# A change to a kernel

A Trainium2 kernel in raw Bass. Each change is traced through the code before it is run; then its result is given, and at the end why.

## The inputs

The reference program's inputs, by name, type and shape:

~~~text
x: float32 [8, 128, 512]
ctx_4096: float32 [8, 128, 512]
pos_BxS2: int32 [8, 128]
mask_BxSxS2_ik0: int32 [8, 128, 128]
mask_1x1xSxS2_ff0: float32 [1, 1, 128, 128]
mask_SxS2_bk0: bool [128, 128]
g_xattn: float32 [4]
g_ffn: float32 [4]
L0_xattn_Wq: float32 [512, 4096]
L0_xattn_Wk: float32 [512, 1024]
L0_xattn_Wv: float32 [512, 1024]
L0_xattn_Wo: float32 [4096, 512]
L0_ffn_base_W: float32 [512, 512]
L0_ffn_gate_W: float32 [28, 512]
L0_ffn_lora_A: float32 [28, 8, 512]
L0_ffn_lora_B: float32 [28, 512, 8]
L1_xattn_q_proj_w: float32 [4096, 512]
L1_xattn_k_proj_w: float32 [1024, 512]
L1_xattn_v_proj_w: float32 [1024, 512]
L1_xattn_o_proj_w: float32 [512, 4096]
L1_xattn_q_norm_w: float32 [128]
L1_xattn_k_norm_w: float32 [128]
L1_ffn_qweight: int32 [512, 512]
L1_ffn_scales: float32 [8192, 1]
L1_ffn_zeros: float32 [8192, 1]
L1_ffn_bias: float32 [512]
L2_xattn_w_q: float32 [512, 512]
L2_xattn_w_k: float32 [128, 512]
L2_xattn_w_v: float32 [128, 512]
L2_xattn_w_out: float32 [512, 512]
L2_ffn_gate_w: float32 [16, 512]
L2_ffn_w_gate_up: float32 [16, 256, 512]
L2_ffn_w_down: float32 [16, 512, 128]
L2_ffn_shared_w_gate_up: float32 [1024, 512]
L2_ffn_shared_w_down: float32 [512, 512]
L3_xattn_Wq: float32 [4096, 512]
L3_xattn_Wk: float32 [1024, 512]
L3_xattn_Wv: float32 [1024, 512]
L3_xattn_Wo: float32 [512, 4096]
L3_xattn_q_norm_w: float32 [128]
L3_xattn_k_norm_w: float32 [128]
L3_ffn_gate_w: float32 [8, 512]
L3_ffn_gate_b: float32 [8]
L3_ffn_expert_w: float32 [8, 512, 512]
L3_ffn_expert_b: float32 [8, 512]
~~~

## The kernel

This version passes the check below. Parts that the changes do not touch are left out, as marked.

~~~python
from collections import defaultdict
from contextlib import ExitStack
import numpy as np
import concourse.bass as bass
from concourse import mybir
F32 = mybir.dt.float32
F32R = mybir.dt.float32r
I32 = mybir.dt.int32
U8 = mybir.dt.uint8
BF16 = mybir.dt.bfloat16
ALU = mybir.AluOpType
ACT = mybir.ActivationFunctionType
AX = mybir.AxisListType.X
P = 128
NB = 8
T = NB * P
D = 512
CH = D // P
G = 8
R = 4
HG = R * P
# ... lines 22 to 29 left out
E2, SHARED_TILES = 16, 4
E3 = 8
TOP2 = 2
TILES2 = TOP2 * T // P + E2 - 1
TILES3 = T // P + E3 - 1
CLEAR = 512
BATCHES = ((0, 6), (6, NB))
# ... lines 37 to 41 left out
LO_ROW = 32
HL = E0 * RANK
# ... lines 44 to 49 left out
SCALE = float(P) ** -0.5
BLOCK = 32
BLOCKS = P // BLOCK
# ... lines 53 to 58 stand in the diff
        self.sem, self.by, self.made, self.numbers, self.counting = sem, by, 0, {}, True
    def of(self, key):
        return self.sem, self.by * (self.numbers.get(key, 0) if self.counting else self.numbers[key])
    def now(self, key):
        self.made += 1
        if self.counting:
            self.numbers[key] = self.made
        assert self.numbers[key] == self.made, key
        return self.sem, self.by
# ... lines 68 to 73 left out
class Schedule:
# ... lines 75 to 77 left out
        self.plan, self.landing, self.asked = [], [], 0
# ... lines 79 to 81 left out
        self.order = []
        self.first, self.units, self.five, self.tables = {}, {}, {}, {}
# ... lines 84 to 88 left out
    def at(self, i, order, name, *args, needs=(), frees=()):
        self.events[i].append((order, len(self.events[i]), name, args, needs, frees))
    def need(self, rows, i, order, kind="float"):
        numbers = [self.asked + m for m in range(len(rows))]
        self.asked += len(rows)
        self.plan.extend((i, order, n, half, kind, row) for n, row in zip(numbers, rows)
                         for half in range(2 if kind in ("float", "quantised") else 1))
        return numbers
    def norm(self, i, stage, b, late=False):
# ... lines 98 to 109 left out
    def attention(self, layer, first, base):
        lag = 6
        units = [(g, b) for g in range(G) for b in range(NB)]
        self.first[layer], self.units[layer] = first, units
        for u, (g, b) in enumerate(units):
# ... lines 115 to 124 left out
                    needs=[five[2], self.ctx[b]])
            self.at(i, 45 if ahead else 70, "project", layer, u, needs=five[0:2],
# ... lines 127 to 150 stand in the diff
    def small_heads(self, first, base):
        self.first[2] = first
# ... lines 153 to 190 left out
        low = self.need([base], done_at[0] + 1, 72)
# ... lines 192 to 212 left out
        first = done_at[-1] + 3
# ... lines 214 to 264 left out
    def ffn3(self, done_at, _):
# ... lines 266 to 274 left out
        first = done_at[-1] + 2
# ... lines 276 to 282 left out
        for j in range(EXTRA3):
            self.at(first + max(0, j - 2), 12, "fetch_weights3", j)
# ... lines 285 to 291 stand in the diff
            if s % 2 == 0:
                if KINDS[layer] == "plain":
# ... lines 294 to 314 left out
        self.plan.sort(key=lambda x: x[:4])
# ... lines 316 to 343 left out
        item = self.landing[0]
# ... lines 345 to 362 left out
    def run(self):
        one = {*self.ctx.values(), self.routers}
        self.fetch(-1)
        for n, order in enumerate((13, 14, 17, 18, 20, 21, 22)):
            self.at(0, order, "next", None, ("pool", "dve")[n % 2])
        end = max(self.events)
# ... lines 369 to 372 left out
            self.at(2 + n, 8, "late_constants", n)
        self.at(3, 71.5, "make_constants")
# ... lines 375 to 381 stand in the diff
                    now, engine = args
# ... lines 383 to 406 left out
def build(nc, io, out, sublayers=8):
    with ExitStack() as ctx:
        def sb(name, shape, dt=F32):
            return ctx.enter_context(nc.sbuf_tensor(name, shape, dt))
        def pb(name, width):
            return ctx.enter_context(nc.psum_tensor(name, [P, width], F32))
        signals = []
        def signal(name, by=1):
            signals.append(Signal(ctx.enter_context(nc.semaphore(name)), by))
            return signals[-1]
        plan = Schedule(sublayers)
        X = sb("X", [P, NB, XW])
        qk = sb("qk", [P, (R + 1) * P])
        sq = sb("sq", [P, (R + 1) * P])
        qT = [sb(f"qT_{k}", [P, HG], F32R) for k in "hl"]
# ... lines 422 to 428 stand in the diff
        pT = [sb(f"pT_{k}", [P, HG], F32R) for k in "hl"]
        oT = [sb(f"oT_{k}", [P, HG], F32R) for k in "hl"]
        tables = sb("tables", [P, NB, P])
        mask13 = sb("mask13", [P, P])
        mask2u = sb("mask2u", [P, P], U8)
# ... lines 434 to 447 stand in the diff
        pw = sb("pw", [P, 8])
# ... lines 449 to 453 left out
        nmx = sb("nmx", [P, 4, R])
# ... lines 455 to 458 left out
        with ExitStack() as until_last_layer:
            def early(name, shape, dt):
                return until_last_layer.enter_context(nc.sbuf_tensor(name, shape, dt))
# ... lines 462 to 469 left out
                mask0 = until_small_heads.enter_context(nc.sbuf_tensor("mask0", [P, NB, P], BF16))
# ... lines 471 to 477 left out
        before, ones = (mid[:, k * P:(k + 1) * P] for k in range(2, 4))
# ... lines 479 to 482 left out
        def f32(ap):
            return ap.bitcast(F32)
        def cols(n, width=P):
            return slice(n * width, (n + 1) * width)
# ... lines 487 to 531 left out
        kbd2 = [ring_slot(slot) for slot, _, _ in plan.lent[0:2]]
# ... lines 533 to 535 left out
        probs2 = [m[:, k, :] for m in (W, S) for k in range(2)]
        slots_x = nc.dram_tensor("slots_x", (E2 * T, XW), F32).ap()
# ... lines 538 to 557 stand in the diff
            signal(n) for n in ("ln_turned", "low", "low_turned", "ffn0", "ffn1", "logits", "gate_up", "down"))
        expanded = signal("expanded")
        ranked, counted, rows_turned, tile_done = (
            signal(n) for n in ("ranked", "counted", "rows_turned", "tile_done"))
        pv2 = signal("pv2")
# ... lines 563 to 569 stand in the diff
        den_summed2 = signal("den_summed2")
        const, stat, normed_x, xnT_lo, dequant, v_lo, summed, normed, roped_v, qT_lo, kT_lo = (
# ... lines 572 to 579 left out
        onehot_made, slot_made, tabled = (signal(n) for n in ("onehot", "slot", "tabled"))
        blocks_made, p_split = signal("blocks"), signal("p_split")
# ... lines 582 to 588 stand in the diff
        cleared, dispatch_in = signal("cleared", 16), signal("dispatch_in", 16)
        y_stored = [signal(f"y_stored{k}", 16) for k in range(2)]
        scattered = [signal(f"scattered{b}", 16) for b in range(4)]
        consts2_in = [signal(f"consts2_in{k}", 16) for k in range(2)]
        rows_in = [signal(f"rows_in{k}", 16) for k in range(4)]
        weight_in = [signal(f"weight_in{k}", 16) for k in range(4)]
        scales_in, cols_in = signal("scales_in", 16), signal("cols_in", 16)
        x_in = [signal(f"x_in{b}", 16) for b in range(NB)]
        small = {n: signal(f"{n}_in", 16) for n in ("ident", "g_xattn", "g_ffn", "pos", "mask0", "mask13", "mask2", "norm_w0",
                                                    "norm_w1", "norm_w2", "norm_w3", "groupmask", "gate_b", "rev", "bias")}
        def unit(layer, u):
            g, b = plan.units[layer][u]
            at = plan.first[layer] + u
            return KINDS[layer], g, b, at % 2, at % VSLOTS
# ... lines 603 to 610 left out
        def per_head(ap):
            return ap.rearrange("p (r k) -> p r k", r=R)
        def blocks_first(ap):
            return ap.rearrange("p (j h q) -> p h j q", j=BLOCKS, q=BLOCK)
        def by_block(ap):
            return ap.rearrange("p (i r q) -> p r i q", i=BLOCKS, q=BLOCK)
        def heads_first(ap):
            return ap.rearrange("p (r i q) -> p r i q", i=BLOCKS, q=BLOCK)
        def turned_keys(ap):
# ... lines 620 to 630 stand in the diff
            n, half, row = item["piece"], item["half"], item["row"]
# ... lines 632 to 680 left out
        def tensor_program(pe):
# ... lines 682 to 727 left out
            def turn_q(layer, u):
                kind, g, b, k, vs = unit(layer, u)
# ... lines 730 to 733 left out
                bank, name = key_bank(layer, u)
                bank_free(name)
# ... lines 736 to 742 stand in the diff
                    pe.matmul(B_s[:, cols(r, 2 * P)], qT[0][:, cols(r)], kT_both[:, :], start=True, stop=False)
                    t = pe.matmul(B_s[:, cols(2 * r)], qT[1][:, cols(r)], kT[0], start=False, stop=True)
                t.then_inc(*scored.now((layer, u)))
                read["sc"] = read["kT"] = sc_read.of((layer, u))
            def turn_p(layer, u):
# ... lines 748 to 1007 left out
        def scalar_program(act):
            v_reader, sq_reader, W_reader, S_reader, qT_reader, oT_reader, pT_reader, spare_reader = {}, [], {}, {}, [], [], [], []
            def copy(dst, src, scale=1.0):
                return act.activation(dst, src, ACT.Copy, scale=scale)
            def load_x(b):
                act.dma_start(X[:, b, 0:D], io["x"][b]).then_inc(*x_in[b].now(0))
            def load_small(name, dst, src):
                act.dma_start(dst, src).then_inc(*small[name].now(0))
            def rows(vec):
                return vec.partition_broadcast(P)
            def prologue():
# ... lines 1019 to 1021 left out
                load_small("mask0", S[:, :, :].rearrange("p s n -> p (s n)").bitcast(I32), io["mask0"])
            def late_constants(part):
# ... lines 1024 to 1030 stand in the diff
                    load_small("mask13", mask13[:, :], io["mask13"])
                else:
# ... lines 1033 to 1048 left out
            def split(i):
                item = plan.items[i]
                if item["kind"] == "quantised":
# ... lines 1052 to 1057 stand in the diff
                copy(halves(item)[0], landing_place(item)).then_inc(*piece_hi.now(i))
            def project(layer, u):
                kind, g, b, k, vs = unit(layer, u)
                act.wait_ge(*qkv.of((layer, u)))
# ... lines 1062 to 1072 left out
            def turn_q(layer, u):
                act.wait_ge(*qk_turned.of((layer, u)))
                for sem, value in qT_reader:
                    act.wait_ge(sem, value)
# ... lines 1077 to 1091 stand in the diff
                    act.wait_ge(*qk_turned.of(b - 1))
                else:
# ... lines 1094 to 1099 stand in the diff
                    act.wait_ge(*ffn1_done.of(NB - 1))
                if b > 1:
                    act.wait_ge(*v_group2.of((b - 2, G - 1)))
                copy(vall2[b % 2][0], B_qkv[:, HG + P:HG + 2 * P]).then_inc(*v_hi.now(b))
# ... lines 1104 to 1125 left out
            def turn_p2(c):
# ... lines 1127 to 1130 left out
                elif c % 2 == 0 and plan.lent[2 + p][1]:
                    by, key = plan.lent[2 + p][1]
# ... lines 1133 to 1135 left out
            def copy_o2(b):
                act.wait_ge(*pv2.of((4 * b + 3, 1)))
                for sem, value in oT_reader:
                    act.wait_ge(sem, value)
                copy(oT[0][:, :], B_oT[:, :]).then_inc(*oT_hi.now(b))
# ... lines 1141 to 1164 stand in the diff
                    W_reader[k] = [p_turned.of((layer, u))]
# ... lines 1166 to 1168 left out
            def turn_p(layer, u):
# ... lines 1170 to 1187 left out
            def low(b, part):
                if part == 0:
# ... lines 1190 to 1192 left out
                    copy(hs[:, b % 2, :], B_pt[:, 0:HL]).then_inc(*low_copied.now(b))
                if part == 5:
                    act.wait_ge(*low_gap.of(b))
# ... lines 1196 to 1201 stand in the diff
                spare_reader[:] = [ffn0_done.of(b)]
            def route2(b):
                act.wait_ge(*logits.of(("ffn2", b)))
# ... lines 1205 to 1266 left out
            def turn3(t):
# ... lines 1268 to 1270 left out
                elif t == 0:
                    act.wait_ge(*logits.of(("ffn3", NB - 1)))
                copy(xT3[t % 4], turn_banks3[t % 2][0][:, :]).then_inc(*rows_hi.now(t))
# ... lines 1274 to 1286 stand in the diff
                if route.made:
                    dve.wait_ge(route.sem, route.made)
            def stepped(ins):
                ins.then_inc(*route.now(route.made))
            def fill_mask0():
                dve.wait_ge(*small["mask0"].of(0))
                dve.tensor_scalar(mask0[:, :, :], S[:, :, :].rearrange("p s (b k) -> p (s b) k", k=P).bitcast(I32), 0.0,
                                  HIDE, ALU.is_equal, ALU.mult).then_inc(*const.now("mask0"))
# ... lines 1295 to 1301 stand in the diff
                dve.tensor_tensor(bias[:, :].rearrange("p (a n) -> p a n", n=P), same, same, ALU.subtract
                                  ).then_inc(*const.now("bias_zero"))
                dve.wait_ge(*small["bias"].of(0))
# ... lines 1305 to 1307 left out
                lo = bias[LO_ROW:LO_ROW + E3 + 1, :]
                sub(lo, biases[LO_ROW:, :], f32(lo)).then_inc(*const.now("bias_lo"))
            def ln_stats(stage, b):
# ... lines 1311 to 1321 left out
            def ln_apply(stage, b):
                _, mean, scale = mean_and_rstd(stage, b)
# ... lines 1324 to 1329 stand in the diff
                if stage == "ffn3":
                    return
# ... lines 1332 to 1335 left out
            def split(i):
# ... lines 1337 to 1350 left out
            def project(layer, u):
# ... lines 1352 to 1366 left out
                elif kind == "rope":
# ... lines 1368 to 1371 left out
                    if u < NB:
                        dve.wait_ge(*rope_in[b].of(0))
                    if u:
                        dve.wait_ge(*roped.of((layer, u - 1)))
# ... lines 1376 to 1382 stand in the diff
                    sub(lo, B_unit[:, HG + P:HG + 2 * P], f32(hi)).then_inc(*v_lo.now((layer, u)))
            def normalise(layer, u):
                kind, g, b, k, vs = unit(layer, u)
# ... lines 1386 to 1392 stand in the diff
                                  unit_bank(layer, u)[0][:, 0:HG + P].rearrange("p (h d) -> p h d", d=P),
                                  rn[:, k, 0:R + 1].unsqueeze(2).to_broadcast([P, R + 1, P]), ALU.mult
                                  ).then_inc(*normed.now((layer, u)))
            def fill_tables():
                dve.wait_ge(*small["mask2"].of(0))
                dve.wait_ge(*small["ident"].of(0))
                dve.tensor_copy(ident_r, ident[:, :])
                dve.tensor_scalar(mask2, mask2u[:, :], -1.0, -HIDE, ALU.add, ALU.mult).then_inc(*mask2_made.now(0))
# ... lines 1401 to 1420 stand in the diff
                dve.tensor_reduce(nmx[:, k, :], S3, AX, ALU.max, negate=True).then_inc(*maxed.now((layer, u)))
# ... lines 1422 to 1425 left out
            def turn_p(layer, u):
                dve.wait_ge(*pT_hi.of((layer, u)))
                sub(pT[1][:, :], B_pt[:, :], f32(pT[0][:, :])).then_inc(*pT_lo.now((layer, u)))
            def blocks_p(layer, u):
# ... lines 1430 to 1538 left out
            def ffn0(b):
                dve.wait_ge(*ffn0_done.of(b))
                add_to_x(b, ffn0_bank(b)[0], gates[:, 4:5], ("ffn0", b))
            def fill_pick():
# ... lines 1543 to 1548 stand in the diff
                add_to_x(b, B_qkv[:, 0:D], gates[:, 5:6], ("ffn1", b))
            def choose2(batch, part):
# ... lines 1551 to 1555 left out
                order = rev[:, 0:E2].unsqueeze(1).to_broadcast([P, n, E2])
# ... lines 1557 to 1601 left out
                dve.tensor_copy(slot2_i[:, :, at], slot2[:, :, at]).then_inc(*slot_made.now(("ffn2", batch)))
# ... lines 1603 to 1666 left out
                dve.tensor_tensor(per_row2[2], other, top, ALU.subtract).then_inc(*route_max.now("ffn2"))
# ... lines 1668 to 1674 left out
                dve.tensor_tensor(per_row2[8], per_row2[7], per_row2[3], ALU.mult).then_inc(*comb_made.now("ffn2"))
# ... lines 1676 to 1773 left out
                dve.tensor_reduce(end3, sums3, AX, ALU.add).then_inc(*tabled.now("end"))
# ... lines 1775 to 1822 left out
                dve.tensor_scalar(hi, expert3[1][rows, :], lane3[rows, :], None, ALU.is_equal).then_inc(*tabled.now("hi"))
# ... lines 1824 to 1846 left out
            parts = {"fill_mask0": fill_mask0, "make_constants": make_constants, "copy_qkv2": project2, "turn_q2": turn_q2,
# ... lines 1848 to 1854 stand in the diff
                     "collect2": collect2, "up": up,
# ... lines 1856 to 1860 left out
        def pool_program(pool):
# ... lines 1862 to 1884 left out
            def project(layer, u):
# ... lines 1886 to 1895 left out
                elif kind == "rope":
# ... lines 1897 to 1899 left out
                    pool.wait_ge(*roped_v.of((layer, u)))
# ... lines 1901 to 1919 stand in the diff
                    pool.wait_ge(*small["groupmask"].of(0))
                if b > 1:
                    pool.wait_ge(*scored.of(2 * R * (b - 2) + 2 * R - 1))
                elif plan.lent[b][1]:
                    by, key = plan.lent[b][1]
# ... lines 1925 to 2017 left out
            def fetch_weights3(j):
# ... lines 2019 to 2025 left out
                sem = (*weight_in, rope_in[ROWS3])[j % 5]
# ... lines 2027 to 2029 left out
            def tile3(t):
                pool.wait_ge(*row_out.of(t))
                if t:
                    pool.wait_ge(*rope_in[(t - 1) % ROWS3].of(("out", t - 1)))
                row = rows3[t % ROWS3]
                pool.indirect_dma_start(out=out_rows, in_=row[:, 0:D], in_offset=None,
# ... lines 2036 to 2042 stand in the diff
            for name, args in plan.order:
                if name in parts:
                    parts[name](*args)
        def sync_program(sync):
# ... lines 2047 to 2075 left out
            def store_p(layer, u):
# ... lines 2077 to 2080 left out
                sync.dma_start(between_p[k].rearrange("(p n) -> p n", p=P), S[:, k, :]).then_inc(*p_stored[k].now((layer, u)))
            def load_p(layer, u):
                k = unit(layer, u)[3]
# ... lines 2084 to 2089 stand in the diff
                sync.dma_start(tables[:, :, :], io["groupcols"].partition_broadcast(P)).then_inc(*cols_in.now(0))
            def clear_slots(n):
                sync.dma_start(slots_x[n * CLEAR:(n + 1) * CLEAR, :], io["zero"]).then_inc(*cleared.now(n))
# ... lines 2093 to 2106 left out
            def fill_dispatch3():
                sync.wait_ge(*x_add.of(("ffn2", NB - 1, TOP2 - 1)))
                sync.dma_start(dispatch[:, 0:DISPATCH3], io["dispatch3"]).then_inc(*dispatch_in.now(0))
# ... lines 2110 to 2122 stand in the diff
        norm_order = [args for name, args in plan.order if name == "ln_apply"]
        ln_place = {args: n % 2 for n, args in enumerate(norm_order)}
        for program in (tensor_program, scalar_program, vector_program, pool_program, sync_program):
            program(Counting())
        for one in signals:
# ... lines 2128 to 2136 left out
    return w.reshape(CH, P, -1).transpose(1, 0, 2)
def _two(w):
# ... lines 2139 to 2144 stand in the diff
    return full
def _two_rows(w):
# ... lines 2147 to 2158 left out
def _layout(i):
    pieces = _big(i["L0_xattn_Wq"], i["L0_xattn_Wk"], i["L0_xattn_Wv"], i["L0_xattn_Wo"])
    low = np.concatenate([i["L0_ffn_lora_A"].reshape(HL, D).T, i["L0_ffn_gate_W"].T], axis=1)
# ... lines 2162 to 2191 left out
        along(number)], axis=1)
# ... lines 2193 to 2198 left out
    return {
# ... lines 2200 to 2213 left out
        "g_ffn": i["g_ffn"],
        "pos": i["pos_BxS2"].T,
# ... lines 2216 to 2223 stand in the diff
        "ident": np.eye(P, dtype=np.float32),
        "groupmask": (groups[:, None] == np.arange(G)[None, :]).astype(np.float32),
# ... lines 2226 to 2233 left out
    io = {n[3:]: nc.dram_tensor(n, a.shape, mybir.dt.from_np(a.dtype), kind="ExternalInput").ap() for n, a in arrays.items()}
# ... lines 2235 to 2239 left out
~~~

## The check

Each version is built for the chip and then run in the instruction-level simulator with its race detector on. The run must end, and the outputs must be finite and agree with the reference within bounds. A version can fail by a data race, a semaphore race, a deadlock, NaN or inf, wrong values, a read of memory that it has not written, or a refusal by the build. The simulator fills memory that was never written with NaN and refuses most reads of bytes that still belong to an earlier tile.

## Change 1, to the kernel above

~~~diff
--- before.py
+++ after.py
@@ -53,6 +53,8 @@
 KINDS = ("rope", "norm", "plain", "norm")
 ASIDE = (0, 1), (0, 3), (3, 1)
 AHEAD = tuple((0, u) for u in range(1, 5))
+TURNED_BY_DMA = {(layer, u) for layer in (0, 1, 3) for u in range(NB, G * NB - 4)}
+LAST_BY_DMA = G * NB - 5
 TURNED_BY_PE = {*((0, u) for u in range(4)), *((3, u) for u in range(G * NB - 4, G * NB))}
 class Signal:
     def __init__(self, sem, by=1):
@@ -127,24 +129,39 @@
                     frees=[(n, "qkv", (layer, u), i + 0.7) for n in five[0:3]] if last else ())
             if KINDS[layer] == "norm":
                 self.at(i + 1, 6 if layer == 1 and u < NB else 10, "normalise", layer, u)
-            self.at(i + 1, 50, "turn_q", layer, u)
-            self.at(i + 1, 50, "split_k", layer, u)
-            self.at(i + 2, 40, "scores", layer, u)
-            self.at(i + 2, 41, "low_scores", layer, u)
-            self.at(i + 2, 56, "mask", layer, u)
-            self.at(i + 2, 71, "exp", layer, u)
-            self.at(i + 3, 9, "probs", layer, u)
-            if (layer, u) in TURNED_BY_PE:
-                self.at(i + lag - 2, 46 if u == 0 and (layer, 1) in AHEAD else 30, "turn_p", layer, u)
+            if (layer, u) in TURNED_BY_DMA:
+                self.at(i + 1, 10.2 if KINDS[layer] == "norm" else 11, "blocks_q", layer, u)
+                self.at(i + 1, 12, "store_q", layer, u)
+                self.at(i + 1, 72, "load_q", layer, u)
+                self.at(i + 2, 13, "split_k", layer, u)
+                self.at(i + 2, 13.5, "split_q", layer, u)
+                self.at(i + 2, 70.5, "scores", layer, u)
+                self.at(i + 3, 4, "mask", layer, u)
+                self.at(i + 3, 16, "exp", layer, u)
+                self.at(i + 3, 40, "probs", layer, u)
+                self.at(i + 3, 42, "blocks_p", layer, u)
+                self.at(i + 3, 42, "store_p", layer, u)
+                self.at(i + 3, 73, "load_p", layer, u)
+                self.at(i + 4, 45, "split_p", layer, u)
             else:
-                self.at(i + 3, 21, "blocks_p", layer, u)
-                self.at(i + 3, 21, "store_p", layer, u)
-                self.at(i + 3, 62, "load_p", layer, u)
-                self.at(i + lag - 2, 60, "split_p", layer, u)
+                self.at(i + 1, 50, "turn_q", layer, u)
+                self.at(i + 1, 50, "split_k", layer, u)
+                self.at(i + 2, 40, "scores", layer, u)
+                self.at(i + 2, 56, "mask", layer, u)
+                self.at(i + 2, 71, "exp", layer, u)
+                self.at(i + 3, 9, "probs", layer, u)
+                if (layer, u) in TURNED_BY_PE:
+                    self.at(i + lag - 2, 46 if u == 0 and (layer, 1) in AHEAD else 30, "turn_p", layer, u)
+                else:
+                    self.at(i + 3, 21, "blocks_p", layer, u)
+                    self.at(i + 3, 21, "store_p", layer, u)
+                    self.at(i + 3, 62, "load_p", layer, u)
+                    self.at(i + lag - 2, 60, "split_p", layer, u)
             self.at(i + lag - 1, 20, "times_v", layer, u)
             self.at(i + lag, 0, "attn_out", layer, u, needs=five[3:5],
                     frees=[(n, "attn_out", (layer, u), i + lag) for n in five[3:5]] if last else ())
-            self.at(i + lag, 10.5 if KINDS[layer] == "norm" else 0, "add_out", layer, u)
+            self.at(i + lag, 10.5 if KINDS[layer] == "norm" or i + lag - 1 - first in range(NB, LAST_BY_DMA + 1) else 0,
+                    "add_out", layer, u)
             if NB <= u < len(units) - NB:
                 self.steady.add(i)
         return [first + units.index((G - 1, b)) + lag for b in range(NB)]
@@ -285,7 +302,7 @@
         return done_at
     def lay_out(self, sublayers):
         self.ctx = {b: self.need([b], 1 + b, 70.5 if b else 69, "ctx")[0] for b in range(NB)}
-        self.routers = self.need([0], 40, 0, "routers")[0]
+        self.routers = self.need([0], 2 * G * NB + 10, 0, "routers")[0]
         first, row, done_at = 1, 0, [0] * NB
         for s in range(sublayers):
             layer = s // 2
@@ -375,7 +392,7 @@
         self.at(5, 74, "make_gates")
         for i in range(1, end + 1):
             for order in ((71, 90) if i < 7 else (15, 90) if i in self.steady else (5, 24, 46, 90)):
-                self.at(i, order, "next", i + order / 100, "dve" if order in (15, 46) else "pool")
+                self.at(i, order, "next", i + order / 100, "dve" if order == 46 else "pool")
         for i in range(end + 1):
             for _, _, name, args, needs, frees in sorted(self.events[i], key=lambda x: x[:2]):
                 if name == "next":
@@ -422,7 +439,10 @@
         kT_both = sb("kT", [P, 2 * P], F32R)
         kT = [kT_both[:, k * P:(k + 1) * P] for k in range(2)]
         v = [sb(f"v_{k}", [P, VSLOTS, P], F32R) for k in "hl"]
+        with ExitStack() as inner_units:
+            q_in = inner_units.enter_context(nc.sbuf_tensor("q_in", [P, BLOCKS, (R + 1) * BLOCK], F32))
         spare = [sb(f"spare_{k}", [P, 2 * P], F32R) for k in "hl"]
+        routers = [sb(f"routers_{k}", [P, CH * E2], F32R) for k in "hl"]
         hsT = [m[0:HL // 2, :] for m in spare]
         S = sb("S", [P, 2, HG])
         W = sb("W", [P, 2, HG])
@@ -434,14 +454,13 @@
         ident = sb("ident", [P, P])
         xn = sb("xn", [P, 2, XW])
         raw = sb("raw", [P, RAWS, HALF])
-        routers = [sb(f"routers_{k}", [P, CH * E2], F32R) for k in "hl"]
         bias = sb("bias", [P, D], F32R)
         pick1 = spare[1][:, P:2 * P]
         gates = sb("gates", [P, 8])
         comb = sb("comb", [P, NB, E2])
         pos = sb("pos", [P, NB], I32)
-        norm_w = sb("norm_w", [P, 4])
-        wqk = sb("wqk", [P, 2])
+        norm_w = sb("norm_w", [P, 8])
+        wqk = sb("wqk", [P, 4])
         groupmask = sb("groupmask", [P, G])
         gate_b = sb("gate_b", [P, E3])
         rev = sb("rev", [P, E0])
@@ -538,20 +557,27 @@
         out_rows = out.rearrange("b p d -> (b p) d")
         slots_y = nc.dram_tensor("slots_y", (TILES2 * P, D), F32).ap()
         between_p = [nc.dram_tensor(f"between_p{k}", (P * HG,), F32).ap() for k in range(2)]
+        between_q = [nc.dram_tensor(f"between_q{k}", (P * (HG + P),), F32).ap() for k in range(2)]
         scales = [tables[:, :, :].rearrange("p a n -> p (a n)")[:, h * HALF:(h + 1) * HALF] for h in range(2)]
         B_qkv = pb("B_qkv", 1024)
-        B_qT = pb("B_qT", 512)[:, :]
         B_s = pb("B_s", 1024)
         B_sc, B_kT = B_s[:, 0:512], B_s[:, 512:1024]
-        B_more = pb("B_more", 1024)
-        B_pt, B_oT = B_more[:, 0:512], B_more[:, 512:1024]
+        B_three = pb("B_three", 1536)
+        B_qT, B_pt, B_oT = (B_three[:, k * 512:(k + 1) * 512] for k in range(3))
+        B_more, B_other = B_three[:, 512:1536], B_three[:, 0:1024]
         def unit_bank(layer, u):
-            return (B_more, ("pt", "oT")) if (layer, u) in ASIDE else (B_qkv, ("qkv",))
+            if (layer, u) in ASIDE:
+                return B_more, ("pt", "oT")
+            return (B_other, ("qT", "pt")) if u % 2 and NB <= u < G * NB - NB else (B_qkv, ("qkv",))
         B_out = pb("B_out", 512)
         def probs_split(layer, u):
             return (pT_lo if (layer, u) in TURNED_BY_PE else p_split).of((layer, u))
         def key_bank(layer, u):
             return (B_pt[:, 0:P], "pt") if NB <= u < G * NB - 2 else (B_out[:, 0:P], "out")
+        def qk_read(layer, u):
+            return (q_blocks if (layer, u) in TURNED_BY_DMA else qk_turned).of((layer, u))
+        def q_split(layer, u):
+            return (q_low if (layer, u) in TURNED_BY_DMA else qT_lo).of((layer, u))
         qkv, qk_turned, scored, p_turned, pv, attn_out = (
             signal(n) for n in ("qkv", "qk_turned", "scored", "p_turned", "pv", "attn_out"))
         ln_turned, low_done, low_turned, ffn0_done, ffn1_done, logits, gate_up, down_done = (
@@ -563,7 +589,8 @@
         tanhed, xnT_hi, piece_hi, v_hi, qk_copied, squared, qT_hi, kT_hi, exped, pT_hi, oT_hi = (
             signal(n) for n in ("tanhed", "xnT_hi", "piece_hi", "v_hi", "qk_copied", "squared", "qT_hi", "kT_hi", "exped",
                                 "pT_hi", "oT_hi"))
-        rows_hi, low_scored = signal("rows_hi"), signal("low_scored")
+        rows_hi, q_blocks, q_low, low_masked = (signal(n) for n in ("rows_hi", "q_blocks", "q_low", "low_masked"))
+        q_stored, q_loaded = ([signal(f"{n}{k}", 16) for k in range(2)] for n in ("q_stored", "q_loaded"))
         y_copied = {"act": signal("y_copied_act"), "dve": signal("y_copied_dve")}
         low_copied, gap_exp, route_exp, hsT_hi, tanh2, act_hi = (
             signal(n) for n in ("low_copied", "gap_exp", "route_exp", "hsT_hi", "tanh2", "act_hi"))
@@ -582,7 +609,7 @@
         p_stored, p_loaded = ([signal(f"{n}{k}", 16) for k in range(2)] for n in ("p_stored", "p_loaded"))
         variance, rstd_done, mean_square, rms, roped, probs, pw_made = (
             signal(n) for n in ("variance", "rstd", "mean_square", "rms", "roped", "probs", "pw"))
-        kbd_made2, v_group2, masked = signal("kbd2"), signal("v_group2"), signal("masked")
+        kbd_made2, v_group2 = signal("kbd2"), signal("v_group2")
         piece_lo = {"dve": signal("piece_lo_dve"), "pool": signal("piece_lo_pool")}
         rope_in = [signal(f"rope{b}", 16) for b in range(NB)]
         landed = [signal(f"landed{k}", 16) for k in range(RAWS)]
@@ -620,11 +647,14 @@
             return ap.rearrange("p (a j) -> p j a", j=BLOCKS)
         def block_keys(ap):
             return ap.rearrange("p (j a) -> p j a", j=BLOCKS)
-        def key_columns(layer, u):
-            bank = key_bank(layer, u)[0]
-            return bank if (layer, u) in TURNED_BY_PE else turned_keys(bank)
-        def key_rows(layer, u, ap):
-            return ap if (layer, u) in TURNED_BY_PE else block_keys(ap)
+        def key_weights(layer, u):
+            which = layer - 1 + ((layer, u) in TURNED_BY_DMA)
+            return wqk[:, which:which + 1]
+        queries_in = q_in[:, :, 0:R * BLOCK].rearrange("p i (r q) -> p r i q", q=BLOCK)
+        keys_in = q_in[:, :, cols(R, BLOCK)].rearrange("p i (a j) -> p j i a", j=BLOCKS)
+        q_turns = xn[:, :, :].rearrange("p a n -> p (a n)")[:, 0:HG + P]
+        def keys_by_part(ap):
+            return ap.rearrange("p (j i a) -> p j i a", j=BLOCKS, i=BLOCKS)
         score_parts = B_s[:, :].rearrange("p (r a k) -> p r a k", r=R, a=2)
         out_bank2 = B_qkv[:, 0:D]
         def halves(item):
@@ -736,7 +766,7 @@
                 pe.transpose(bank, qk[:, cols(R)], ident[:, :]).then_inc(*qk_turned.now((layer, u)))
                 read["qT"], read[name] = qT_lo.of((layer, u)), kT_lo.of((layer, u))
             def scores(layer, u):
-                pe.wait_ge(*qT_lo.of((layer, u)))
+                pe.wait_ge(*q_split(layer, u))
                 pe.wait_ge(*kT_lo.of((layer, u)))
                 bank_free("sc", "kT")
                 for r in range(R):
@@ -1024,7 +1054,7 @@
                 if part == 0:
                     load_small("bias", W[0:LO_ROW + E3 + 1, 0, :], io["bias"])
                     for n in range(4):
-                        load_small(f"norm_w{n}", norm_w[:, n:n + 1], io["norm_w"][n])
+                        load_small(f"norm_w{n}", norm_w[:, 2 * n:2 * n + 2], io["norm_w"][n])
                 elif part == 1:
                     load_small("g_xattn", gates[:, 0:4], rows(io["g_xattn"]))
                     load_small("g_ffn", gates[:, 4:8], rows(io["g_ffn"]))
@@ -1052,6 +1082,9 @@
                     act.wait_ge(*dequant.of(("scale", i)))
                 else:
                     act.wait_ge(*landed[item["raws"][0]].of(i))
+                if item["kind"] == "routers":
+                    act.wait_ge(*q_low.of((1, LAST_BY_DMA)))
+                    act.wait_ge(*kT_lo.of((1, LAST_BY_DMA)))
                 if item["half"] == 0 and item["kind"] in ("float", "quantised") and item["freed"]:
                     by, key = item["freed"]
                     act.wait_ge(*freed_by[by].of(key))
@@ -1077,15 +1110,24 @@
                 copy(qT[0][:, :], B_qT).then_inc(*qT_hi.now((layer, u)))
             def split_k(layer, u):
                 kind = KINDS[layer]
-                act.wait_ge(*qk_turned.of((layer, u)))
+                by_dma = (layer, u) in TURNED_BY_DMA
+                act.wait_ge(*(q_loaded[unit(layer, u)[3]] if by_dma else qk_turned).of((layer, u)))
                 for sem, value in qT_reader:
                     act.wait_ge(sem, value)
                 if layer == 3 and u == 0:
                     act.wait_ge(*kbd_made2.of(NB - 1))
-                scale = wqk[:, layer // 2:layer // 2 + 1] if kind == "norm" else 1.0
+                scale = key_weights(layer, u) if kind == "norm" else 1.0
                 if kind == "norm" and u == 0:
                     act.wait_ge(*const.of("wqk"))
-                copy(key_rows(layer, u, kT[0]), key_columns(layer, u), scale).then_inc(*kT_hi.now((layer, u)))
+                if by_dma:
+                    copy(keys_by_part(kT[0]), keys_in, scale).then_inc(*kT_hi.now((layer, u)))
+                else:
+                    copy(block_keys(kT[0]), turned_keys(key_bank(layer, u)[0]), scale).then_inc(*kT_hi.now((layer, u)))
+            def split_q(layer, u):
+                act.wait_ge(*q_loaded[unit(layer, u)[3]].of((layer, u)))
+                for sem, value in qT_reader:
+                    act.wait_ge(sem, value)
+                copy(heads_first(qT[0][:, :]), queries_in).then_inc(*qT_hi.now((layer, u)))
             def project2(b):
                 act.wait_ge(*qkv.of(b))
                 if b:
@@ -1094,6 +1136,8 @@
                     act.wait_ge(*qk_turned.of((1, len(plan.units[1]) - 1)))
                 copy(qk[:, :], B_qkv[:, 0:HG + P]).then_inc(*qk_copied.now(b))
                 if b == 0:
+                    act.wait_ge(*q_low.of((1, LAST_BY_DMA)))
+                    act.wait_ge(*kT_lo.of((1, LAST_BY_DMA)))
                     for sem, value in spare_reader:
                         act.wait_ge(sem, value)
                 if b == 1:
@@ -1141,24 +1185,16 @@
                 oT_reader[:] = [attn_out.of(b)]
             def scores(layer, u):
                 qT_reader[:] = [scored.of((layer, u))]
-            def low_scores(layer, u):
-                k = unit(layer, u)[3]
-                act.wait_ge(*scored.of((layer, u)))
-                if layer == 0 and u == 0:
-                    act.wait_ge(*const.of("mask0"))
-                if layer == 3 and u < 2:
-                    for t in range(TILES2 - 2, TILES2):
-                        act.wait_ge(*y_stored[t % 2].of((2, t)))
-                elif k in S_reader:
-                    act.wait_ge(*S_reader[k])
-                copy(per_head(S[:, k, :]), score_parts[:, :, 1, :], SCALE).then_inc(*low_scored.now((layer, u)))
             def exp(layer, u):
                 kind, g, b, k, vs = unit(layer, u)
                 act.wait_ge(*maxed.of((layer, u)))
                 for token in W_reader.get(k, ()):
                     act.wait_ge(*token)
                 for r in range(R):
-                    t = act.activation(W[:, k, cols(r)], S[:, k, cols(r)], ACT.Exp, bias=nmx[:, k, r:r + 1],
+                    probs_r, scores_r = W[:, k, cols(r)], S[:, k, cols(r)]
+                    if (layer, u) in TURNED_BY_PE:
+                        probs_r, scores_r = turned_keys(probs_r), block_keys(scores_r)
+                    t = act.activation(probs_r, scores_r, ACT.Exp, bias=nmx[:, k, r:r + 1],
                                        accum_out=den[:, k, r:r + 1])
                 t.then_inc(*exped.now((layer, u)))
                 if (layer, u) in TURNED_BY_PE:
@@ -1196,6 +1232,9 @@
                     act.activation(r1[:, 3:4], r1[:, 2:3], ACT.Exp).then_inc(*gap_exp.now(b))
             def turn_low(b):
                 act.wait_ge(*low_turned.of(b))
+                if b == 0:
+                    act.wait_ge(*q_low.of((0, LAST_BY_DMA)))
+                    act.wait_ge(*kT_lo.of((0, LAST_BY_DMA)))
                 for sem, value in spare_reader:
                     act.wait_ge(sem, value)
                 copy(hsT[0], B_kT[0:HH, 0:2 * P]).then_inc(*hsT_hi.now(b))
@@ -1274,13 +1313,14 @@
             prologue()
             parts = {"copy_qkv2": project2, "turn_q2": turn_q2, "exp2": exp2, "turn_p2": turn_p2, "oT2": copy_o2,
                      "load_x": load_x, "late_constants": late_constants, "make_gates": make_gates, "make_constants": make_constants, "ln_turn": ln_turn,
-                     "split": split, "project": project, "turn_q": turn_q, "split_k": split_k, "scores": scores, "low_scores": low_scores, "exp": exp, "turn_p": turn_p, "split_p": split_p, "times_v": times_v, "low": low,
+                     "split": split, "project": project, "turn_q": turn_q, "split_k": split_k, "split_q": split_q, "scores": scores, "exp": exp, "turn_p": turn_p, "split_p": split_p, "times_v": times_v, "low": low,
                      "turn_low": turn_low, "route2": route2, "weigh2": weigh2, "turn2": turn2, "load_rows2": load_rows2, "expand2": expand2,
                      "turn_act2": turn_act2, "contract2": contract2, "up": up, "turn3": turn3}
             for name, args in plan.order:
                 if name in parts:
                     parts[name](*args)
         def vector_program(dve):
+            S_reader = {}
             def sub(dst, a, b):
                 return dve.tensor_tensor(dst, a, b, ALU.subtract)
             def then():
@@ -1295,7 +1335,7 @@
             def make_constants():
                 for n in range(4):
                     dve.wait_ge(*small[f"norm_w{n}"].of(0))
-                dve.tensor_tensor(wqk[:, :], norm_w[:, 0:2], norm_w[:, 2:4], ALU.mult).then_inc(*const.now("wqk"))
+                dve.tensor_tensor(wqk[:, :], norm_w[:, 0:4], norm_w[:, 4:8], ALU.mult).then_inc(*const.now("wqk"))
                 biases = W[0:LO_ROW + E3 + 1, 0, :]
                 dve.wait_ge(*small["ident"].of(0))
                 same = ident[:, :].unsqueeze(1).to_broadcast([P, D // P, P])
@@ -1324,6 +1364,9 @@
                 dve.wait_ge(*rstd_done.of((stage, b)))
                 if ln_turned.numbers and normed_x.made > 1:
                     dve.wait_ge(ln_turned.sem, normed_x.made - 1)
+                if stage in ("ffn0", "ffn1", "ffn3") and b < 2:
+                    layer = int(stage[3:])
+                    dve.wait_ge(*q_stored[unit(layer, LAST_BY_DMA)[3]].of((layer, LAST_BY_DMA)))
                 dve.tensor_scalar(normed_rows(stage, b), X[:, b, 0:D], mean, scale, ALU.subtract, ALU.mult
                                   ).then_inc(*normed_x.now((stage, b)))
             def ln_turn(stage, b):
@@ -1376,7 +1419,7 @@
                     dve.tensor_tensor(sq3.rearrange("p h (a d) -> p h a d", a=2), bank.rearrange("p h (a d) -> p h a d", a=2),
                                       cos, ALU.mult)
                     if u:
-                        dve.wait_ge(*qk_turned.of((layer, u - 1)))
+                        dve.wait_ge(*qk_read(layer, u - 1))
                     dve.tensor_tensor(qk3[:, :, 0:half], bank[:, :, half:P], sin, ALU.mult)
                     dve.tensor_tensor(qk3[:, :, half:P], bank[:, :, 0:half], sin, ALU.mult).then_inc(*roped_v.now((layer, u)))
                     dve.wait_ge(*roped_v.of((layer, u)))
@@ -1386,7 +1429,7 @@
                 dve.wait_ge(*rms.of((layer, u)))
                 dve.wait_ge(*v_lo.of((layer, u)))
                 if u or layer == 1:
-                    dve.wait_ge(*qk_turned.of((layer, u - 1) if u else (0, len(plan.units[0]) - 1)))
+                    dve.wait_ge(*(qk_read(layer, u - 1) if u else qk_read(0, len(plan.units[0]) - 1)))
                 else:
                     dve.wait_ge(*rows_turned.of((2, TILES2 - 1)))
                 dve.tensor_tensor(qk[:, :].rearrange("p (h d) -> p h d", d=P),
@@ -1401,20 +1444,45 @@
             def turn_q(layer, u):
                 dve.wait_ge(*qT_hi.of((layer, u)))
                 sub(qT[1][:, :], B_qT, f32(qT[0][:, :])).then_inc(*qT_lo.now((layer, u)))
+            def blocks_q(layer, u):
+                k = unit(layer, u)[3]
+                dve.wait_ge(*{"rope": roped, "norm": normed}[KINDS[layer]].of((layer, u)))
+                if u == NB:
+                    dve.wait_ge(*ln_turned.of((f"attn{layer}", NB - 1)))
+                else:
+                    dve.wait_ge(*q_stored[1 - k].of((layer, u - 1)))
+                dve.transpose(blocks_first(q_turns), qk[:, :].rearrange("p (h j q) -> p h j q", j=BLOCKS, q=BLOCK)
+                              ).then_inc(*q_blocks.now((layer, u)))
             def split_k(layer, u):
-                kind, g, b, k, vs = unit(layer, u)
-                bank = key_columns(layer, u)
-                hi, lo = (key_rows(layer, u, m) for m in kT)
+                kind = KINDS[layer]
+                if (layer, u) in TURNED_BY_DMA:
+                    turned, (hi, lo) = keys_in, (keys_by_part(m) for m in kT)
+                else:
+                    turned, (hi, lo) = turned_keys(key_bank(layer, u)[0]), (block_keys(m) for m in kT)
                 dve.wait_ge(*kT_hi.of((layer, u)))
                 if kind == "rope":
-                    sub(lo, bank, f32(hi)).then_inc(*kT_lo.now((layer, u)))
+                    sub(lo, turned, f32(hi)).then_inc(*kT_lo.now((layer, u)))
                 else:
-                    dve.scalar_tensor_tensor(out=lo, in0=bank, scalar=wqk[:, layer // 2:layer // 2 + 1], in1=f32(hi),
+                    dve.scalar_tensor_tensor(out=lo, in0=turned, scalar=key_weights(layer, u), in1=f32(hi),
                                              op0=ALU.mult, op1=ALU.subtract).then_inc(*kT_lo.now((layer, u)))
             def mask(layer, u):
-                k = unit(layer, u)[3]
+                kind, g, b, k, vs = unit(layer, u)
                 S3 = per_head(S[:, k, :])
-                dve.wait_ge(*masked.of((layer, u)))
+                m = mask0[:, b, :] if kind == "rope" else mask13[:, :]
+                dve.wait_ge(*scored.of((layer, u)))
+                if layer == 0 and u == 0:
+                    dve.wait_ge(*const.of("mask0"))
+                if layer == 1 and u == 0:
+                    dve.wait_ge(*small["mask13"].of(0))
+                if layer == 3 and u < 2:
+                    for t in range(TILES2 - 2, TILES2):
+                        dve.wait_ge(*y_stored[t % 2].of((2, t)))
+                elif k in S_reader:
+                    dve.wait_ge(*S_reader[k])
+                S_reader[k] = (exped if (layer, u) in TURNED_BY_PE else p_stored[k]).of((layer, u))
+                dve.scalar_tensor_tensor(out=S3, in0=score_parts[:, :, 1, :], scalar=SCALE, in1=m.unsqueeze(1).to_broadcast([P, R, P]),
+                                         op0=ALU.mult, op1=ALU.add).then_inc(*low_masked.now((layer, u)))
+                dve.wait_ge(*low_masked.of((layer, u)))
                 dve.scalar_tensor_tensor(out=S3, in0=score_parts[:, :, 0, :], scalar=SCALE, in1=S3, op0=ALU.mult, op1=ALU.add
                                          ).then_inc(*sc_read.now((layer, u)))
                 dve.wait_ge(*sc_read.of((layer, u)))
@@ -1543,6 +1611,7 @@
                 row, lo_row = (ident[:, c:c + 1].to_broadcast([P, P]) for c in (E3, LO_ROW + E3))
                 dve.wait_ge(*small["ident"].of(0))
                 dve.wait_ge(*ffn0_done.of(NB - 1))
+                dve.wait_ge(*q_low.of((1, LAST_BY_DMA)))
                 dve.tensor_tensor(pick1, row, lo_row, ALU.add).then_inc(*pick_made.now(0))
             def ffn1(b):
                 dve.wait_ge(*ffn1_done.of(b))
@@ -1848,7 +1917,7 @@
                      "max2": max2, "sum2": sum2, "turn_p2": turn_p2,
                      "oT2": copy_o2, "add_out2": project_out2,
                      "ln_stats": ln_stats, "ln_apply": ln_apply, "ln_turn": ln_turn, "split": split, "project": project,
-                     "normalise": normalise, "fill_tables": fill_tables, "turn_q": turn_q, "split_k": split_k, "mask": mask,
+                     "normalise": normalise, "fill_tables": fill_tables, "turn_q": turn_q, "blocks_q": blocks_q, "split_k": split_k, "mask": mask,
                      "probs": denominators, "turn_p": turn_p, "blocks_p": blocks_p, "times_v": times_v, "add_out": output, "low": low,
                      "turn_low": turn_low, "ffn0": ffn0, "fill_pick": fill_pick, "ffn1": ffn1, "choose2": choose2, "both2": both2_made,
                      "slots2": slots2, "table2": table2, "weigh2": weigh2, "apply2": apply2, "expand2": expand2, "contract2": contract2,
@@ -1901,19 +1970,10 @@
                     pool.tensor_tensor(qk3[:, :, 0:half], sq3[:, :, 0:half], qk3[:, :, 0:half], ALU.subtract)
                     pool.tensor_tensor(qk3[:, :, half:P], sq3[:, :, half:P], qk3[:, :, half:P], ALU.add
                                        ).then_inc(*roped.now((layer, u)))
-            def low_scores(layer, u):
-                kind, g, b, k, vs = unit(layer, u)
-                S3 = per_head(S[:, k, :])
-                m = mask0[:, b, :] if kind == "rope" else mask13[:, :]
-                if layer == 1 and u == 0:
-                    pool.wait_ge(*small["mask13"].of(0))
-                pool.wait_ge(*low_scored.of((layer, u)))
-                if (layer, u) in TURNED_BY_PE:
-                    S4 = S[:, k, :].rearrange("p (r a j) -> p r a j", r=R, j=BLOCKS)
-                    by_token = m.rearrange("p (j a) -> p a j", j=BLOCKS).unsqueeze(1).to_broadcast([P, R, BLOCK, BLOCKS])
-                    pool.tensor_tensor(S4, S4, by_token, ALU.add).then_inc(*masked.now((layer, u)))
-                else:
-                    pool.tensor_tensor(S3, S3, m.unsqueeze(1).to_broadcast([P, R, P]), ALU.add).then_inc(*masked.now((layer, u)))
+            def split_q(layer, u):
+                pool.wait_ge(*qT_hi.of((layer, u)))
+                pool.tensor_tensor(heads_first(qT[1][:, :]), queries_in, heads_first(f32(qT[0][:, :])), ALU.subtract
+                                   ).then_inc(*q_low.now((layer, u)))
             def turn_q2(b):
                 pool.wait_ge(*kT_lo.of(b))
                 if b == 0:
@@ -2036,7 +2096,7 @@
                                         out_offset=bass.IndirectOffsetOnAxis(ap=row[:, D + 2:D + 3].bitcast(I32), axis=0)
                                         ).then_inc(*rope_in[t % ROWS3].now(("out", t)))
             prologue()
-            parts = {"rope": rope, "ln_stats": ln_stats, "split": split, "project": project, "low_scores": low_scores, "probs": normalise_p, "split_p": split_p,
+            parts = {"rope": rope, "ln_stats": ln_stats, "split": split, "project": project, "split_q": split_q, "probs": normalise_p, "split_p": split_p,
                      "turn_q2": turn_q2, "group_v2": group_v2, "sum2": sum2, "scatter2": scatter2,
                      "fetch_weights2": fetch_weights2, "fetch_rows2": fetch_rows2, "gather2": gather2, "scatter3": scatter3,
                      "fetch_rows3": fetch_rows3, "fetch_weights3": fetch_weights3, "tile3": tile3}
@@ -2084,6 +2144,25 @@
                 sync.wait_ge(*p_stored[k].of((layer, u)))
                 sync.dma_start(W[:, k, :].rearrange("p (i n) -> p i n", i=BLOCKS),
                                between_p[k].rearrange("(i p n) -> p i n", i=BLOCKS, p=P)).then_inc(*p_loaded[k].now((layer, u)))
+            def store_q(layer, u):
+                k = unit(layer, u)[3]
+                sync.wait_ge(*q_blocks.of((layer, u)))
+                if q_loaded[k].made:
+                    sync.wait_ge(q_loaded[k].sem, q_loaded[k].by * q_loaded[k].made)
+                sync.dma_start(between_q[k].rearrange("(p n) -> p n", p=P), q_turns).then_inc(*q_stored[k].now((layer, u)))
+            def load_q(layer, u):
+                k = unit(layer, u)[3]
+                sync.wait_ge(*q_stored[k].of((layer, u)))
+                if u > NB:
+                    sync.wait_ge(*q_low.of((layer, u - 1)))
+                    sync.wait_ge(*kT_lo.of((layer, u - 1)))
+                elif layer == 1:
+                    sync.wait_ge(*ffn0_done.of(NB - 1))
+                elif layer == 3:
+                    sync.wait_ge(*v_group2.of((NB - 1, G - 1)))
+                    sync.wait_ge(*logits.of(("ffn2", NB - 1)))
+                sync.dma_start(q_in[:, :, :], between_q[k].rearrange("(i p n) -> p i n", i=BLOCKS, p=P)
+                               ).then_inc(*q_loaded[k].now((layer, u)))
             def fill_tables():
                 last = max(i["id"] for i in plan.items if i["kind"] == "quantised")
                 sync.wait_ge(*dequant.of(("scale", last)))
@@ -2110,13 +2189,13 @@
             def load_weights3(e):
                 sync.wait_ge(*qkv.of((3, len(plan.units[3]) - 1)))
                 sync.dma_start(weight3(e), io["experts"][cols(e), :]).then_inc(*x_in[e].now("w"))
-            parts = {"load": load, "store_p": store_p, "load_p": load_p, "fill_tables": fill_tables, "clear_slots": clear_slots,
+            parts = {"load": load, "store_p": store_p, "load_p": load_p, "store_q": store_q, "load_q": load_q, "fill_tables": fill_tables, "clear_slots": clear_slots,
                      "fill_dispatch2": fill_dispatch2, "load_weights2": load_weights2, "contract2": contract2,
                      "fill_dispatch3": fill_dispatch3, "load_weights3": load_weights3}
             for name, args in plan.order:
                 if name in parts:
                     parts[name](*args)
-            for done in (*landed, *p_stored, *p_loaded, scales_in, cols_in, cleared, *consts2_in, dispatch_in, *y_stored, *scattered, *rows_in, *weight_in, *x_in, *small.values(), *rope_in):
+            for done in (*landed, *p_stored, *p_loaded, *q_stored, *q_loaded, scales_in, cols_in, cleared, *consts2_in, dispatch_in, *y_stored, *scattered, *rows_in, *weight_in, *x_in, *small.values(), *rope_in):
                 if done.made:
                     sync.wait_ge(done.sem, done.by * done.made)
         x_last = {}
@@ -2139,6 +2218,8 @@
     return [w[:, 0:2].reshape(P, PIECE), w[:, 2:4].reshape(P, PIECE)]
 def _keys_by_block(mask):
     return np.ascontiguousarray(mask.reshape(*mask.shape[:-1], BLOCK, BLOCKS).swapaxes(-1, -2)).reshape(mask.shape)
+def _dims_by_block(w):
+    return np.stack([w, w.reshape(BLOCKS, BLOCK).T.reshape(P)], axis=1)
 def _pad(w):
     full = np.zeros((P, PIECE), np.float32)
     full[:w.shape[0], :w.shape[1]] = w
@@ -2216,8 +2297,8 @@
         "mask0": _keys_by_block(i["mask_BxSxS2_ik0"].transpose(1, 0, 2)).reshape(P, NB * P),
         "mask13": _keys_by_block(i["mask_1x1xSxS2_ff0"].reshape(P, P)),
         "mask2": i["mask_SxS2_bk0"].view(np.int32),
-        "norm_w": np.stack([i["L1_xattn_q_norm_w"], i["L3_xattn_q_norm_w"], i["L1_xattn_k_norm_w"],
-                            i["L3_xattn_k_norm_w"]])[:, :, None],
+        "norm_w": np.stack([_dims_by_block(i["L1_xattn_q_norm_w"]), _dims_by_block(i["L3_xattn_q_norm_w"]),
+                            _dims_by_block(i["L1_xattn_k_norm_w"]), _dims_by_block(i["L3_xattn_k_norm_w"])]),
         "bias": _two_rows(np.concatenate([i["L3_ffn_expert_b"], i["L1_ffn_bias"][None, :]])),
         "gate_b": i["L3_ffn_gate_b"],
         "rope": np.concatenate([cos, sin], axis=1).astype(np.float32),
~~~

### Trace

1. The diff, hunk by hunk.
 - `TURNED_BY_DMA` (layers 0, 1, 3, u = 8..59) and `LAST_BY_DMA` = 59 are new.
 - `attention` gains a second event list; `add_out` changes order; the routers' need moves from 40 to 138; one `next` engine changes.
 - `q_in` is allocated in an ExitStack that closes at once; `routers` moves; `norm_w` and `wqk` double.
 - `between_q`, `B_three`, `B_other`, `qk_read`, `q_split` are new; `unit_bank` changes.
 - Signals `q_blocks`, `q_low`, `low_masked`, `q_stored`, `q_loaded` come in; `low_scored` and `masked` go.
 - PE: `scores` waits on `q_split`. ACT: `split_k`, `split_q`, overlay waits, `exp` reordering. DVE: `blocks_q`, `split_k`, both mask steps, overlay waits. Pool: `split_q`. SP: `store_q`, `load_q`. Host: `_dims_by_block`.

2. `q_in` overlay. Per partition `q_in` is 4 x 160 x 4 = 2560 B. `spare` takes 2 x 1024 and `routers` 2 x 256, also 2560 B, so q_in shares their bytes. Are the sharers ordered? `turn_low(0)` waits `q_low` and `kT_lo` of (0, 59). `load_q` at (1, 8) waits `ffn0_done.of(NB - 1)`. The routers' split and `project2(0)` wait on (1, 59). `load_q` at (3, 8) waits `v_group2` and the ffn2 logits. The printed sharers are covered. `fill_pick` waits only `q_low`, and its place relative to DVE's `split_k(1, 59)` is in lines left out.

3. `q_turns` in `xn`. `blocks_q` at u = 8 waits `ln_turned` of attn b = 7; later trips wait `q_stored[1 - k]` of u - 1. `ln_apply` for ffn0, ffn1 and ffn3 waits `q_stored` of unit 59 for b < 2, which covers both xn slots. This closes.

4. Layout. `blocks_q` gives q_turns[32i+r, j, h, q] = qk[32i+q, h, 32j+r]. The flat address is 20480i + (4r+j)160 + 32h + q, so the load puts dim 32j+r on partition 4r+j. Queries and keys share that permutation, and `_dims_by_block` gives w[32j+r] at 4r+j. `which` gives columns 0/1 for layer 1 and 2/3 for layer 3, matching `norm_w` columns 2n, 2n+1. Keys: token 32i+4a+j goes to 32j+8i+a, the same as `block_keys`. The values are right.

5. DMA semaphores. `store_q(u)` waits for every earlier load on `q_loaded[k]`; `load_q(u)` waits `q_stored[k]` of u and, past u = 8, `q_low` and `kT_lo` of u - 1. Each semaphore has at most one DMA in flight, so the full 16 means landed, as the Trainium skill's DMA page requires.

6. PSUM and mask. Banks are 2 + 2 + 3 + 1 = 8. `B_other` spans banks qT and pt and is named as such; PE's use of these names is in lines left out. The mask's two DVE steps each have one PSUM tensor input, which the skill's PSUM page allows, and `low_masked` separates them. `S_reader` waits `exped` or `p_stored` of the slot's last unit. The PE-turned units now store S in block order, and `exp` writes W back in token order. Closed.

7. Single-buffered `qT` and `kT`: is each overwrite ordered after the scores that read the old contents? The ACT guard is `for sem, value in qT_reader`, and `qT_reader` is set in ACT's `scores` part, at that event's place in `plan.order`.
 - Old-style neighbours: `turn_q(u+1)` is at (i+2, 50), `scores(u)` at (i+2, 40). The guard names scored(u).
 - Entry, 7 to 8: `scores(7)` is at (i8+1, 40), `split_k(8)` at (i8+2, 13). The guard names scored(7).
 - Middle, 30 to 31: `scores(30)` is at (i30+2, 70.5), `split_k(31)` at (i30+3, 13). Correct.
 - Exit, 59 to 60: unit 59 has `scores` at (i59+2, 70.5). Unit 60 is not in the set, so `turn_q` and `split_k` are at (i60+1, 50) = (i59+2, 50). Order 50 comes before 70.5.
 The assignment of i is left out, but `at = plan.first[layer] + u` and the returned `first + units.index(...) + lag` fit i = first + u.

8. Following that exit on the engines. When ACT emits `turn_q(60)`, `qT_reader` still holds scored(58). ACT therefore waits only `qk_turned` of 60 and scored of 58, then writes `copy(qT[0][:, :], B_qT)`. PE's queue holds `turn_q(60)` first and `scores(59)` after it, so the `qk_turned` increment precedes `scores(59)`. PE's `scores(59)` waits `q_low(59)` and `kT_lo(59)`; nothing makes ACT wait for it. ACT's write of qT[0] and PE's read of qT[0] for unit 59 are unordered.

9. Does another wait restore the order? DVE's `turn_q(60)` itself waits only `qT_hi(60)` and writes qT[1], which Pool's `split_q(59)` writes and PE's `scores(59)` still has to read. Pool also reads qT[0] there while ACT may write it. `split_k(60)` on ACT uses the same stale `qT_reader` and overwrites kT[0] before `scores(59)`. `bank_free` on PE protects banks, not these SBUF tiles. The suspicion stands, and it repeats in layers 0, 1 and 3.

10. Deadlock on this path: `turn_q(60)` needs `normalise(60)` or the rope of 60, which wait `q_blocks(59)`, already earlier in the order. No cycle appears, so the run reaches the unordered accesses.

11. Weighing. The overlay, permutation and DMA handshakes hold on the printed lines. The exit from the DMA units is unprotected on every schedule: unit 60 overwrites `qT` and `kT` while unit 59's scores and Pool split are still outstanding. Wrong scores could follow, but the race detector should meet the unordered accesses first, in layer 0. The forecast is a data race; the remaining doubt is the left-out definition of i.

Verdict before the run: it fails with a data race (chance of passing: 12 in 100).

### Result

The version was refused by the build.

~~~text
AssertionError: scalar_tensor_tensor: in0 lowers to [[640, 128], [1, 4], [160, 4], [4, 8]], which has 3 free dimensions of more than one element; the compiler back end takes at most two besides the partition dimension (contiguous dimensions merge: slice or rearrange the operand so that they do, or issue one scalar_tensor_tensor per outer index) (the compiler back end: "ScalarTensorTensor instruction requires 2D or 3D inputs")
  line 2318, in kernel: build(nc, io, out, sublayers)
  line 2212, in build: block.vector(vector_program)
  line 1929, in vector_program: parts[name](*args)
  line 1466, in split_k: dve.scalar_tensor_tensor(out=lo, in0=turned, scalar=key_weights(layer, u), in1=f32(hi),
~~~

## Trying a fix

The build refuses DVE's `split_k`. `keys_in` has dims j, i, a; a row of `q_in` block i is (R + 1) * BLOCK = 160 elements, so their steps and counts are [1, 4], [160, 4], [4, 8] after the partition pair [640, 128]. None merge, while `scalar_tensor_tensor` takes at most two free dimensions. The change's `turned, (hi, lo) = keys_in, ...` sets it off in norm layers. The repair can issue one instruction per j, leaving [160, 4], [4, 8], with the increment on the last. The mask's two calls have only two free dimensions. The refusal also hides the fault of trace steps 7 to 9: unit 59's `scores` at 70.5 follow unit 60's `turn_q` and `split_k` at 50. Placing those scores at 40 updates `qT_reader` first.

~~~diff
--- before.py
+++ after.py
@@ -136,5 +136,5 @@
                 self.at(i + 2, 13, "split_k", layer, u)
                 self.at(i + 2, 13.5, "split_q", layer, u)
-                self.at(i + 2, 70.5, "scores", layer, u)
+                self.at(i + 2, 70.5 if u < LAST_BY_DMA else 40, "scores", layer, u)
                 self.at(i + 3, 4, "mask", layer, u)
                 self.at(i + 3, 16, "exp", layer, u)
@@ -1464,6 +1464,8 @@
                     sub(lo, turned, f32(hi)).then_inc(*kT_lo.now((layer, u)))
                 else:
-                    dve.scalar_tensor_tensor(out=lo, in0=turned, scalar=key_weights(layer, u), in1=f32(hi),
-                                             op0=ALU.mult, op1=ALU.subtract).then_inc(*kT_lo.now((layer, u)))
+                    for j in range(BLOCKS) if (layer, u) in TURNED_BY_DMA else (slice(None),):
+                        t = dve.scalar_tensor_tensor(out=lo[:, j], in0=turned[:, j], scalar=key_weights(layer, u),
+                                                     in1=f32(hi)[:, j], op0=ALU.mult, op1=ALU.subtract)
+                    t.then_inc(*kT_lo.now((layer, u)))
             def mask(layer, u):
                 kind, g, b, k, vs = unit(layer, u)
~~~

Each instruction now has two free dimensions on `keys_in` and one run of 32 in `kT`; the last alone increments `kT_lo`, so counts stay. Unit 59's scores at 40 come after its splits at 13 and 13.5 and after unit 58's mask at 4, so no wait turns circular, and unit 60's copies wait for `scored` of 59. Left-out lines, such as the bank bookkeeping on PE and the order of `fill_pick`, may still hide a race. A pass is somewhat more likely than not. Chance of passing: 66 in 100.

The patched version passed the check.

The pass confirms that `split_k` with one `scalar_tensor_tensor` per j is accepted and right in the simulator; nothing was run on a chip. The patch cures the refusal and keeps the DMA turning. In the DMA-turned units of the norm layers it issues four DVE instructions in place of one, and PE now queues unit 59's `scores` earlier, so work between 40 and 70.5 stands behind its waits. No run shown here had `split_k` repaired without the move to 40, so the race it addresses is not proven.

## Why change 1 failed

The rule comes from the back end, as the message states it: `scalar_tensor_tensor` takes at most two free dimensions once contiguous ones merge.

Before the change `in0` was `key_columns`, the bank itself or `turned_keys(bank)`, so it had at most two. Layer 0 is "rope" and passes the same three-dimensional view to `sub`, a `tensor_tensor`. The patched version still does so, and the build accepts it.

On a chip. The build refuses this version, so no program exists and nothing reaches a chip.

The trace in hindsight. No step counted the dimensions of `in0=turned` in `split_k`. Step 4 worked through the layout behind that view, checked the permutation and closed with "The values are right". Step 6 looked at operand legality for the mask alone. The printed `keys_in` has three letters after p in `"p j i a"`, against two in `turned_keys`, and feeds `scalar_tensor_tensor`. That was visible, though the limit itself first appears in the message.

Step 11 forecast the race as met first; a refusal while building precedes any run. Step 10's conclusion that "the run reaches the unordered accesses" is false for the same reason.

The exit fault of steps 7 to 9 follows from the printed orders, if i is first + u as step 7 infers, but no run showed it. In the patched version ACT's `scores` of 59 sets `qT_reader` before unit 60's copies. PE's `scores` of 59 waits for `q_low` and `kT_lo`, so that guard also covers Pool's and DVE's accesses.

To carry over. When an operand of an existing instruction is redirected to a new rearranged view, write out its [step, count] list, merge contiguous dimensions and count the free ones for that instruction: here `scalar_tensor_tensor` allowed two and the view had three.
